# A change to a kernel

A Trainium2 kernel in raw Bass. Each change is traced through the code before it is run; then its result is given, and at the end why.

## The inputs

From the reference program:

~~~python
kernel_name = 'mk_cond_seq_d2_seqx_r8_58cd03'
~~~

The reference program's inputs, by name, type and shape:

~~~text
x: float32 [2, 512, 128]
cond_1024: float32 [2, 128]
L0_cond_ln1_g: float32 [128]
L0_cond_ln1_b: float32 [128]
L0_cond_ln2_g: float32 [128]
L0_cond_ln2_b: float32 [128]
L0_cond_ada_w: float32 [128, 768]
L0_cond_ada_b: float32 [768]
L0_cond_grid_wq: float32 [128, 128]
L0_cond_grid_wk: float32 [128, 128]
L0_cond_grid_wv: float32 [128, 128]
L0_cond_grid_wo: float32 [128, 128]
L0_cond_reg_wq: float32 [128, 128]
L0_cond_reg_wk: float32 [128, 128]
L0_cond_reg_wv: float32 [128, 128]
L0_cond_reg_wo: float32 [128, 128]
L0_cond_ent_wq: float32 [128, 128]
L0_cond_ent_wk: float32 [128, 128]
L0_cond_ent_wv: float32 [128, 128]
L0_cond_ent_wo: float32 [128, 128]
L0_cond_sem_wq: float32 [128, 128]
L0_cond_sem_wk: float32 [128, 128]
L0_cond_sem_wv: float32 [128, 128]
L0_cond_sem_wo: float32 [128, 128]
L0_cond_fus_wg: float32 [512, 4]
L0_cond_fus_bg: float32 [4]
L0_cond_fus_wo: float32 [128, 128]
L0_cond_ffn_w1: float32 [128, 512]
L0_cond_ffn_w2: float32 [512, 128]
L0_cond_ffn_w3: float32 [128, 512]
L1_cond_norm_g: float32 [128]
L1_cond_norm_b: float32 [128]
L1_cond_Wq: float32 [128, 128]
L1_cond_bq: float32 [128]
L1_cond_Wk: float32 [128, 128]
L1_cond_bk: float32 [128]
L1_cond_Wv: float32 [128, 128]
L1_cond_bv: float32 [128]
L1_cond_emb_W: float32 [128, 256]
L1_cond_emb_b: float32 [256]
L1_cond_sn_g: float32 [128]
L1_cond_sn_b: float32 [128]
L1_cond_out_W: float32 [128, 128]
L1_cond_out_b: float32 [128]
~~~

## The kernel

This version passes the check below. Parts that the changes do not touch are left out, as marked.

~~~python
from contextlib import ExitStack
import concourse.bass as bass
from concourse import mybir
F32 = mybir.dt.float32
BF16 = mybir.dt.bfloat16
ALU = mybir.AluOpType
ACT = mybir.ActivationFunctionType
AX = mybir.AxisListType
P = 128
B, S, D = 2, 512, 128
T = B * S
NT = T // P
QT = S // P
H, DH = 16, 8
G = 4
NG = H // G
F = 512
FT = F // P
SCALE = 1.0 / DH ** 0.5
TERMS = 6
DATA = TERMS * DH
MROW = 64
OUTS = 16 * 2 * 3
LOADS = 16 * (2 + 1)
ROWS = MROW + 3 * G
STEPS = 2 * B * NG
VW = 32
WARM = 20
LOOPED = STEPS // 4 - 1
C_GAIN, C_BIAS, C_NG, C_NB, C_BK, C_COND, C_ADA, C_END = 0, 3, 6, 7, 8, 9, 11, 17
A_W, A_GW, A_ID, A_HM, A_LM, A_END = 17, 17 + 768, 17 + 1024, 17 + 1152, 17 + 1280, 17 + 1304
R_G, R_BQ, R_BV, R_OB, R_COND, R_FB, R_END = 0, 256, 384, 512, 640, 896, 900
W_WO, W_FWO, W_FWG, W_W1, W_W3, W_W2, W_QV, W_K, W_OUT, W_END = (
    0, 512, 640, 656, 1168, 1680, 2192, 2448, 2576, 2704)
def program(nc, x, pk_a, pk_b, pk_c, rows, cst_bf, stk_c, stk_o, out):
    ctx = ExitStack()
    with ctx:
        def sb(name, shape, dt=F32):
            return ctx.enter_context(nc.sbuf_tensor(name, shape, dt))
        def sem(name):
            return ctx.enter_context(nc.semaphore(name))
        qk_dram = [[nc.dram_tensor(f"qk_{t}{s}", [B * NG, G, DH, TERMS, S], BF16).ap() for s in "kq"] for t in "gs"]
        x_sb = sb("x_sb", [P, NT, D])
        pa = sb("pa", [P, A_END])
        wb = sb("wb", [P, 1536])
        wc = sb("wc", [P, W_END])
        rw = sb("rw", [P, R_END])
        cb = sb("cb", [P, 2 * P], BF16)
        stk = sb("stk", [ROWS, 4, 2, G, S], BF16)
        nxb = sb("nx", [P, B, S])
        nxs = sb("nxs", [P, B, S])
        vc = sb("vc", [P, 2, B * NG, QT, G * DH])
        vb = sb("vb", [P, 4, QT, G, VW])
        prod = sb("prod", [P, 5 * NT * D])
        parts_mem = sb("parts", [P, 4, 3, B, S], BF16)
        kv = sb("kv", [P, 5, 2, NT, D])
        ql = sb("ql", [P, 2, NT, D])
        o_sb = sb("o_sb", [P, 2, QT, B * NG + 1, G * DH])
        oev = sb("oev", [P, S])
        mneg = sb("mneg", [P, 2, G * QT])
# ... lines 61 to 82 left out
        pv = prod[:, :].rearrange("p (n t d) -> p n t d", n=5, t=NT)
        o_loc = pv[:, 1:4:2]
        woT_sb = oev[:, :].rearrange("p (i c) -> p i c", i=4)
        ident = pa[:, A_ID:A_ID + P]
        hmask = pa[:, A_HM:A_HM + P]
        lmask = pa[:, A_LM:A_LM + 3 * NT]
        ident_b, diag_b = cb[:, 0:P], cb[:, P:2 * P]
        oT_sb = kvf[:, 0:2048].rearrange("p (n i c) -> p n i c", n=QT, i=4)
        xh = kvf[:, 2048:3072].rearrange("p (t d) -> p t d", t=NT)
        nT = kvf[:, 3072:4096].rearrange("p (b s) -> p b s", b=B)
        th = kvf[:, 4096:5120].rearrange("p (n s) -> p n s", n=2)
        hv = kvf[:, 5120:6144].rearrange("p (n s) -> p n s", n=2)
        q_sb = kvf[:, 6144:7168].rearrange("p (t d) -> p t d", t=NT)
        v_sb = kvf[:, 7168:8192].rearrange("p (t d) -> p t d", t=NT)
        ctx_sb = kvf[:, 8192:8448].rearrange("p (b d) -> p b d", b=B)
        kx = kvf[:, 8448:9472].rearrange("p (b s) -> p b s", b=B)
        u_sb = a_buf.rearrange("p n g s -> p (n g s)").rearrange("p (f b s) -> p f b s", f=FT, b=B)
        kt_sb = prod[:, 0:1024].rearrange("p (t d) -> p t d", t=NT)
        qT_sb = prod[:, 1024:2048].rearrange("p (b s) -> p b s", b=B)
        hT = prod[:, 2048:3072].rearrange("p (b s) -> p b s", b=B)
        t4 = prod[:, 3072:4096].rearrange("p (b s) -> p b s", b=B)
        xgb = prod[:, 4096:5120].rearrange("p (t d) -> p t d", t=NT)
        rowmx = ql[:, 0].rearrange("p t d -> p (t d)")
        gate = rowmx[:, 0:32].rearrange("p (k j c) -> p k j c", k=NT // 2, j=2)
        gate_r = rowmx[:, 32:48].rearrange("p (k n j) -> p k n j", k=NT // 2, n=2)
        gate_3 = rowmx[:, 48:80].rearrange("p (k j c) -> p k j c", k=NT // 2, j=2)
        qmx = rowmx[:, 96:224].rearrange("p (b c) -> p b c", b=B)
        qsm = rowmx[:, 224:352].rearrange("p (b c) -> p b c", b=B)
        ksm = rowmx[:, 352:368].rearrange("p (b c) -> p b c", b=B)
        cgb = rowmx[:, 368:624].rearrange("p (b d) -> p b d", b=B)
        cgh = rowmx[:, 624:880].rearrange("p (b d) -> p b d", b=B)
        OUT_BANKS = ((0, 1, 7), (2, 3, 4), (0, 1, 7), (0, 1, 7))
        OW = D + 4
        LAST = ((0, 1, 7), (2, 3, 4))
        ps = ctx.enter_context(nc.psum_tensor("ps", [P, 8, 512], F32))
        def bank(i):
            return ps[:, i, :]
        names = """warm_in warmed x0_in x1_in pa_in wqk_in wb_in wo_in wc_in rw_in cst_in grid0_out sem0_out grid1_out sem1_out kv_moved out_done
          dve_chain act_chain gp_chain tanh_c siluT silb_ready ada_mm gr_mm ga_ready gr_ready var1 rstd1 xh1_ready xT1
          nx_ready nxs_ready qk_mm part1 resid1 part2 part3 tok_mm tok_act ones_set
          primed s_ready s_max split_step m_split mt_ready mt_evac st_ready st_free a_free o_evac ot_ready o_norm o_rec
          loc_scores loc_max loc_soft loc_exp loc_sum loc_inv loc_out
          woT woT_sb fold_mm fold_sb oT oT_sb p_mm logits gate_exp x1_step
          var2 rstd2 xh2_ready xT2 nx2 h_mm h_tanh h_v u_ready y_mm x2_done
          var3 rstd3 xh3_ready xT3 nx3 qv_mm k_mm q_max qv_ready q_exp k_max k_exp kt_mm kt_sb ctx_mm ctx_sb qT qT_sb
          yl_mm var4 rstd4 xh4_ready xT4 h4 h4_tanh u4 z_mm o_ready gb_ready""".split()
        sm = {n: sem(n) for n in names}
        load_done = [sem(f"load_done{u}") for u in range(4)]
        v_done = [sem(f"v_done{u}") for u in range(4)]
        m_done = [sem(f"m_done{u}") for u in range(4)]
        def chainer(eng, s):
            count = [0]
            def link(ins):
                count[0] += 1
                ins.then_inc(s, 1)
                eng.wait_ge(s, count[0])
            return link
        block = ctx.enter_context(nc.Block())
        qk_out = [[sm["grid0_out"], sm["grid1_out"]], [sm["sem0_out"], sm["sem1_out"]]]
        @block.sync
        def _(sp):
# ... lines 144 to 156 left out
            def parts_out(i):
                b, n = i // 4, i % 4
                ty, side = n // 2, n % 2
                dst = qk_dram[ty][side].rearrange("(b g) h d j q -> b (g h d) j q", b=B)[b]
                runs = ((5, 1, 0), (3, 2, 0), (0, 3, 0)) if side else ((0, 3, 0), (3, 2, 1), (5, 1, 2))
                for k, (j0, c, first) in enumerate(runs):
                    sp.wait_ge(sm[f"part{k + 1}"], i + 1)
                    src = parts_mem[:, n, first:first + (c if side else 1), b, :]
                    sp.dma_start(dst[:, j0:j0 + c, :], src if side else src.broadcast_to([P, c, S])) \
                        .then_inc(qk_out[ty][b], 16)
            def load(u, bg):
                for side in range(2):
                    src = qk_dram[u % 2][side].rearrange("n h d j q -> n (d j) h q")
                    sp.dma_start(stk[0:DATA, u, side, :, :], src[bass.ds(bg, 1)].rearrange("o r h q -> (o r) h q")) \
                        .then_inc(load_done[u], 16)
                sp.dma_start(stk[MROW:ROWS, u, 1, :, :].rearrange("r h q -> r (h q)"), stk_o[:, G * S:2 * G * S]) \
                    .then_inc(load_done[u], 16)
            def max_rows(step, u):
                sp.wait_ge(sm["mt_evac"], step + 1)
                sp.dma_start(stk[MROW:ROWS, u, 1, :, :],
                             mrow[:, u % 2, :].unsqueeze(1).broadcast_to([3 * G, G, S])).then_inc(m_done[u], 16)
            def neighbours():
                sp.wait_ge(sm["tok_act"], 3 * NT)
                for slot, to, at, edge, tile_to, tile_at in ((0, 1, 0, 0, 1, 0), (2, 0, 1, P - 1, 0, 1)):
                    far = P - 1 - edge
                    end = (NT - 1) * (edge > 0)
                    for dst, src in ((kv[to:to + P - 1, slot], kv[at:at + P - 1, 1]),
                                     (kv[edge:edge + 1, slot, :, tile_to:tile_to + NT - 1],
                                      kv[far:far + 1, 1, :, tile_at:tile_at + NT - 1]),
                                     (kv[edge:edge + 1, slot, :, end], kv[edge:edge + 1, 1, :, end])):
                        sp.dma_start(dst, src).then_inc(sm["kv_moved"], 16)
            for i in range(3):
                parts_out(i)
# ... lines 190 to 201 left out
            for ty in range(2):
                sp.wait_ge(qk_out[ty][1], OUTS)
            def steps(it, last):
                for u in range(4):
                    n = 4 * it + u
                    if not (last and u == 3):
                        max_rows(n + 1, (u + 1) % 4)
                    if not last:
                        sp.wait_ge(sm["a_free"], 2 + 4 * (n + 1))
                        load(u, 2 * (it + 1) + u // 2)
# ... lines 212 to 220 left out
        def _(gp):
            link = chainer(gp, sm["gp_chain"])
            link(gp.memset(mhalf[:, :], -0.5))
            def inv_std(k, eps, t0, t1, var, ready):
                gp.wait_ge(*var)
                link(gp.tensor_scalar(rstd[:, k, t0:t1], mv[:, k, t0:t1, 1], eps, None, ALU.add))
                gp.tensor_tensor(rstd[:, k, t0:t1], rstd[:, k, t0:t1], mhalf[:, t0:t1], ALU.pow).then_inc(ready, 1)
# ... lines 228 to 234 left out
            def spread_v(u, bg):
                gp.tensor_copy(vb[:, u, :, :, 0:DH].rearrange("p k h (o c) -> p o k h c", o=1),
                               vc[:, u % 2, bass.ds(bg, 1)].rearrange("p o k (h c) -> p o k h c", h=G)).then_inc(v_done[u], 1)
# ... lines 238 to 272 left out
            for a in range(2):
                o8 = o_loc[:, a].rearrange("p t (h d) -> p (t h) d", d=DH)
                ins = gp.tensor_tensor(o8, o8, lsm[:, a, :].unsqueeze(2).broadcast_to([P, NT * H, DH]), ALU.mult)
            ins.then_inc(sm["loc_out"], 1)
            gp.wait_ge(sm["rw_in"], 16)
            cond = rw[:, R_COND:R_COND + 256].rearrange("p (b d) -> p b d", b=B)
# ... lines 279 to 290 left out
        def max_evac(act, step, par):
            act.wait_ge(sm["mt_ready"], step + 1)
            act.activation(mrow[:, par, :], bank(7)[0:3 * G, 0:S // 2].bitcast(BF16), ACT.Copy).then_inc(sm["mt_evac"], 1)
        @block.scalar
        def _(act):
# ... lines 296 to 327 left out
            for j in range(NT, 3 * NT):
                act.wait_ge(sm["tok_mm"], j + 1)
                src = bank(2 + j % 4)
                if j < 2 * NT:
                    dst = kv[:, 1:4:2, :, j - NT, :]
                    act.activation(dst, src.rearrange("p (n a d) -> p n a d", n=2, a=2), ACT.Copy).then_inc(sm["tok_act"], 1)
                else:
                    act.activation(kv[:, 4, :, j - 2 * NT, :], src[:, 0:256].rearrange("p (a d) -> p a d", a=2), ACT.Copy) \
                        .then_inc(sm["tok_act"], 1)
                if j == 15:
                    max_evac(act, 0, 0)
            def o_evac(n):
                act.wait_ge(sm["a_free"], 4 * n + 2)
                act.wait_ge(sm["ot_ready"], n + 1)
                act.activation(oev[:, :], bank(6), ACT.Copy).then_inc(sm["o_evac"], 1)
            def steps(it, last):
                for u in range(4):
                    n = 4 * it + u
                    for kt in range(QT):
                        act.wait_ge(sm["a_free"], 4 * n + kt + 1)
                        for p in range(2):
                            act.wait_ge(sm["st_ready"], 8 * n + 2 * kt + p + 1)
                            act.activation(a_buf[:, kt % 2, 2 * p:2 * p + 2, :], ps[:, 2 + 2 * p:4 + 2 * p, :], ACT.Exp) \
                                .then_inc(sm["st_free"], 1)
                            if kt == 0 and p == 1:
                                o_evac(n)
                            if kt == 2 and p == 0 and not (last and u == 3):
                                max_evac(act, n + 1, (u + 1) % 2)
                        if last and u == 0 and kt == 1:
                            act.wait_ge(sm["loc_soft"], 1)
                            act.activation(ls[:, :], ls[:, :], ACT.Exp).then_inc(sm["loc_exp"], 1)
            def gate_exp(k):
                act.wait_ge(sm["logits"], k + 1)
                act.activation(gate[:, k], gate[:, k], ACT.Exp).then_inc(sm["gate_exp"], 1)
            act.wait_ge(sm["grid1_out"], OUTS)
            act.wait_ge(sm["sem1_out"], OUTS)
# ... lines 364 to 366 left out
            steps(LOOPED, True)
            o_evac(STEPS)
            def nx2(b):
                act.wait_ge(sm["xT2"], b + 1)
                act.activation(nT[:, b, :], bank((5, 0)[b]), ACT.Identity, scale=ga[:, 1, b:b + 1],
                               bias=ba[:, 1, b:b + 1]).then_inc(sm["nx2"], 1)
            def h_tanh(b, f):
                n = FT * b + f
                act.wait_ge(sm["h_mm"], n + 1)
                if n >= 2:
                    act.wait_ge(sm["h_v"], n - 1)
                act.activation(th[:, n % 2], bank(2 + 2 * (n % 2)), ACT.Tanh, scale=0.5).then_inc(sm["h_tanh"], 1)
            def nx3(b):
                act.wait_ge(sm["xT3"], b + 1)
                act.activation(nT[:, b, :], bank(LAST[b][0]), ACT.Identity, scale=pa[:, C_NG:C_NG + 1],
                               bias=pa[:, C_NB:C_NB + 1]).then_inc(sm["nx3"], 1)
            def k_exp(b):
                act.wait_ge(sm["k_max"], b + 1)
                act.activation(kx[:, b, :], bank(LAST[b][2]), ACT.Exp, bias=ksm[:, b, 2:3],
                               accum_out=ksm[:, b, 3:4]).then_inc(sm["k_exp"], 1)
            def q_exp(b):
                act.wait_ge(sm["q_max"], b + 1)
                qb = q_sb[:, QT * b:QT * (b + 1), :]
                act.activation(qb, qb, ACT.Exp).then_inc(sm["q_exp"], 1)
            def k_copy(b):
                act.wait_ge(sm["kt_mm"], b + 1)
                act.activation(kt_sb[:, QT * b:QT * (b + 1), :], bank(LAST[b][2]).rearrange("p (t d) -> p t d", t=QT),
                               ACT.Copy).then_inc(sm["kt_sb"], 1)
            def q_copy(b):
                act.wait_ge(sm["qT"], b + 1)
                act.activation(qT_sb[:, b, :], bank(LAST[b][0]), ACT.Copy).then_inc(sm["qT_sb"], 1)
            def h4(b):
                act.wait_ge(sm["xT4"], b + 1)
                act.activation(hT[:, b, :], bank(LAST[b][0]), ACT.Identity, scale=ga[:, 2, b:b + 1],
                               bias=ba[:, 2, b:b + 1]).then_inc(sm["h4"], 1)
                act.wait_ge(sm["h4"], b + 1)
                act.activation(t4[:, b, :], hT[:, b, :], ACT.Tanh, scale=0.5).then_inc(sm["h4_tanh"], 1)
            def o_copy(t):
                act.wait_ge(sm["oT"], t + 1)
                act.activation(oT_sb[:, t % QT], bank(5 + t % 2).rearrange("p (i c) -> p i c", i=4), ACT.Copy) \
                    .then_inc(sm["oT_sb"], 1)
            for t in range(QT):
                o_copy(t)
            gate_exp(0)
            o_copy(4)
            gate_exp(1)
            for t in range(5, NT):
                o_copy(t)
            gate_exp(2)
            nx2(0)
            h_tanh(0, 0)
            h_tanh(0, 1)
            gate_exp(3)
            h_tanh(0, 2)
            h_tanh(0, 3)
            nx2(1)
            h_tanh(1, 0)
            h_tanh(1, 1)
            nx3(0)
            h_tanh(1, 2)
            k_exp(0)
            q_exp(0)
            h_tanh(1, 3)
            k_copy(0)
            q_copy(0)
            nx3(1)
            k_exp(1)
            q_exp(1)
            h4(0)
            k_copy(1)
            q_copy(1)
            h4(1)
        @block.vector
        def _(dve):
            link = chainer(dve, sm["dve_chain"])
            def stats(k, t, src):
                link(dve.bn_stats(bst[:, t, :], src))
                return dve.bn_aggr(mv[:, k, t, :], bst[:, t, :])
            def normalise(k, t, dst, src):
                return dve.tensor_scalar(dst, src, mv[:, k, t, 0:1], rstd[:, k, t:t + 1], ALU.subtract, ALU.mult)
            dve.memset(parts_mem[:, 0, 0, 0, :], 0.0).then_inc(sm["warm_in"], 1)
            for b in range(B):
# ... lines 449 to 479 left out
            for i in range(9):
                if i < 8:
                    b, n = i // 4, i % 4
                    dve.wait_ge(sm["part1"], i + 1)
                    if i >= 3:
                        dve.wait_ge(sm["part3"], i - 2)
                    dve.scalar_tensor_tensor(resid[i % 3], bank(4 + n), SCALE if n % 2 else 1.0, parts_mem[:, n, 0, b, :],
                                             ALU.mult, ALU.subtract).then_inc(sm["resid1"], 1)
                if i >= 1:
# ... lines 489 to 493 left out
            def row_max(step, r, par):
                dve.wait_ge(sm["s_ready"], 16 * step + r + 1)
                dve.tensor_reduce(mneg[:, par, r:r + 1], bank(r % 2), AX.X, ALU.max, negate=True) \
                    .then_inc(sm["s_max"], 1)
            def split(step, par, k):
                m = mneg[:, par, :].rearrange("p (h q) -> p q h", h=G)
                r = mres[:, par, :].rearrange("p (h q) -> p q h", h=G)
                if k == 0:
                    dve.wait_ge(sm["s_max"], 16 * (step + 1))
                else:
                    dve.wait_ge(sm["split_step"], 4 * step + k)
                if k == 0:
                    dve.tensor_copy(mprt[:, par, :, 0, :], m).then_inc(sm["split_step"], 1)
                elif k == 1:
                    dve.tensor_tensor(r, m, mprt[:, par, :, 0, :], ALU.subtract).then_inc(sm["split_step"], 1)
                elif k == 2:
                    dve.tensor_copy(mprt[:, par, :, 1, :], r).then_inc(sm["split_step"], 1)
                elif k == 3:
                    dve.tensor_tensor(r, r, mprt[:, par, :, 1, :], ALU.subtract).then_inc(sm["split_step"], 1)
                else:
                    dve.tensor_copy(mprt[:, par, :, 2, :], r).then_inc(sm["m_split"], 1)
            def o_inv(n):
                t7 = bank(7).rearrange("p (n c) -> p n c", c=VW)
                dve.wait_ge(sm["ot_ready"], n + 2)
                dve.reciprocal(orec[:, :].unsqueeze(2), t7[:, :, DH:DH + 1]).then_inc(sm["o_rec"], 1)
            def o_norm(n, ty, slot):
                t4d = bank(7).rearrange("p (q h c) -> p q h c", q=QT, c=VW)
                dve.wait_ge(sm["o_rec"], n + 1)
                dst = o_sb[:, ty, :, bass.ds(slot, 1), :].rearrange("p q o (h d) -> p q (o h) d", d=DH)
                inv = orec[:, :].rearrange("p (q h) -> p q h", q=QT).unsqueeze(3).broadcast_to([P, QT, G, DH])
                dve.tensor_tensor(dst, t4d[:, :, :, 0:DH], inv, ALU.mult).then_inc(sm["o_norm"], 1)
            def fold():
                dve.wait_ge(sm["fold_mm"], 1)
                for i, n, bk in ((0, 3, 6), (3, 1, 7)):
                    src = bank(bk)[:, 0:n * (D + 4)].rearrange("p (i c) -> p i c", i=n)
                    for b in range(B):
                        dve.tensor_tensor(wop[:, b, i:i + n, 0:D], src[:, :, 0:D],
                                          gr[:, b:b + 1, 0:D].broadcast_to([P, n, D]), ALU.mult)
                    ins = dve.tensor_copy(wop[:, :, i:i + n, D:D + 4],
                                          src[:, :, D:D + 4].unsqueeze(1).broadcast_to([P, B, n, 4]))
                ins.then_inc(sm["fold_sb"], 1)
                dve.wait_ge(sm["fold_sb"], 1)
                dve.memset(bank(6), 1.0).then_inc(sm["primed"], 1)
            for step in range(2):
                for r in range(4 * G):
                    row_max(step, r, step)
                    if step == 1 and r < 5:
                        split(0, 0, r)
                    if step == 0 and r == 8:
                        fold()
            def steps(it, last):
                for u in range(4):
                    n = 4 * it + u
                    ahead = not (last and u >= 2)
                    for kt in range(QT):
                        for r in range(4 * kt, 4 * kt + 4):
                            if ahead:
                                row_max(n + 2, r, u % 2)
                            if r < 5 and not (last and u == 3):
                                split(n + 1, (u + 1) % 2, r)
                            if r == 4:
                                o_inv(n)
                            if r == 5:
                                o_norm(n, (u + 1) % 2, 2 * it + (u + 1) // 2)
                            if last and (u, r) in ((0, 11), (0, 15), (1, 3), (1, 7)):
                                c = NT * H // 4 * (2 * u + (r % 8 == 7 or r == 15))
                                dve.wait_ge(sm["loc_sum"], 1)
                                dve.reciprocal(lsm[:, :, c:c + NT * H // 4], lsm[:, :, c:c + NT * H // 4]) \
                                    .then_inc(sm["loc_inv"], 1)
            def gate_logits(k):
                g, g3 = gate[:, k], gate_3[:, k]
                b0, _, b3 = OUT_BANKS[k]
                dve.wait_ge(sm["p_mm"], 2 * (k + 1))
                first3 = ps[:, b0:b0 + 2, 0:3 * OW].rearrange("p j (i c) -> p j c i", i=3)
                fourth = bank(b3)[:, 0:2 * OW].rearrange("p (j c) -> p j c", j=2)
                dve.tensor_reduce(g, first3[:, :, D:OW, :], AX.X, ALU.add)
                link(dve.tensor_tensor(g3, fourth[:, :, D:OW], rw[:, R_FB:R_FB + 4].unsqueeze(1).broadcast_to([P, 2, 4]),
                                       ALU.add))
                link(dve.tensor_tensor(g, g, g3, ALU.add))
                link(dve.tensor_reduce(gate_r[:, k, 0], g, AX.X, ALU.max))
                dve.tensor_tensor(g, g, gate_r[:, k, 0].unsqueeze(2).broadcast_to([P, 2, 4]), ALU.subtract) \
                    .then_inc(sm["logits"], 1)
            def x1_pair(k):
                g = gate[:, k]
                dve.wait_ge(sm["gate_exp"], k + 1)
                link(dve.tensor_reduce(gate_r[:, k, 1], g, AX.X, ALU.add))
                link(dve.reciprocal(gate_r[:, k, 1], gate_r[:, k, 1]))
                link(dve.tensor_tensor(g, g, gate_r[:, k, 1].unsqueeze(2).broadcast_to([P, 2, 4]), ALU.mult))
                for m in range(8):
                    j, i = m % 2, m // 2
                    t = 2 * k + j
                    if m >= 2:
                        dve.wait_ge(sm["x1_step"], 8 * k + m - 1)
                    src = bank(OUT_BANKS[k][j])[:, OW * i:OW * i + D] if i < 3 else \
                        bank(OUT_BANKS[k][2])[:, OW * j:OW * j + D]
                    dve.scalar_tensor_tensor(x_sb[:, t, :], src, g[:, j, i:i + 1], x_sb[:, t, :], ALU.mult, ALU.add) \
                        .then_inc(sm["x1_step"], 1)
            def norm_stats(k, b, src, ready):
                for t in range(QT):
                    ins = dve.bn_stats(bst[:, QT * b + t, :], src[:, t, :])
                link(ins)
                for t in range(QT):
                    ins = dve.bn_aggr(mv[:, k, QT * b + t, :], bst[:, QT * b + t, :])
                ins.then_inc(ready, 1)
            def xhat(k, b, src, var, inv, ready):
                dve.wait_ge(inv, b + 1)
                dve.wait_ge(var, b + 1)
                for t in range(QT):
                    normalise(k, QT * b + t, xh[:, QT * b + t, :], src[:, t, :]).then_inc(ready, 1)
            def tiles(b):
                return x_sb[:, QT * b:QT * (b + 1), :]
            def stats2(b):
                dve.wait_ge(sm["x1_step"], 16 * (b + 1))
                norm_stats(1, b, tiles(b), sm["var2"])
            def xh2(b):
                xhat(1, b, tiles(b), sm["var2"], sm["rstd2"], sm["xh2_ready"])
# ... lines 610 to 615 left out
            steps(LOOPED, True)
            o_inv(STEPS)
            o_norm(STEPS, 1, B * NG)
            def ffn(b, f):
                n = FT * b + f
                dve.wait_ge(sm["h_tanh"], n + 1)
                dve.scalar_tensor_tensor(hv[:, n % 2], th[:, n % 2], 1.0, bank(2 + 2 * (n % 2)), ALU.add, ALU.mult) \
                    .then_inc(sm["h_v"], 1)
                dve.wait_ge(sm["h_v"], n + 1)
                dve.tensor_tensor(u_sb[:, f, b, :], hv[:, n % 2], bank(3 + 2 * (n % 2)), ALU.mult).then_inc(sm["u_ready"], 1)
            def x2(b):
                dve.wait_ge(sm["y_mm"], b + 1)
                hb = xh[:, QT * b:QT * (b + 1), :]
                link(dve.tensor_tensor(hb, bank(6).rearrange("p (t d) -> p t d", t=QT),
                                       gr[:, b:b + 1, D:2 * D].broadcast_to([P, QT, D]), ALU.mult))
                dve.tensor_tensor(tiles(b), tiles(b), hb, ALU.add).then_inc(sm["x2_done"], 1)
                dve.wait_ge(sm["x2_done"], b + 1)
                norm_stats(2, b, tiles(b), sm["var3"])
            def xh3(b):
                xhat(2, b, tiles(b), sm["var3"], sm["rstd3"], sm["xh3_ready"])
            def k_max(b):
                k = ksm[:, b, :]
                dve.wait_ge(sm["k_mm"], b + 1)
                link(dve.tensor_reduce(k[:, 0:1], bank(LAST[b][2]), AX.X, ALU.max))
                link(dve.tensor_tensor(k[:, 1:2], k[:, 0:1], pa[:, C_BK:C_BK + 1], ALU.add))
                dve.tensor_tensor(k[:, 2:3], pa[:, C_BK:C_BK + 1], k[:, 1:2], ALU.subtract).then_inc(sm["k_max"], 1)
            def heads(b):
                return q_sb[:, QT * b:QT * (b + 1), :].rearrange("p t (h d) -> p (t h) d", d=DH)
            def q_max(b):
                dve.wait_ge(sm["qv_mm"], b + 1)
                x0 = LAST[b][0]
                qv = ps[:, x0:x0 + 2, :].rearrange("p n (t c) -> p (n t) c", t=2)
                link(dve.tensor_tensor(q_sb[:, QT * b:QT * (b + 1), :], qv[:, :, 0:D],
                                       rw[:, R_BQ:R_BQ + P].unsqueeze(1).broadcast_to([P, QT, D]), ALU.add))
                link(dve.tensor_reduce(qmx[:, b, :], heads(b), AX.X, ALU.max))
                dve.tensor_tensor(heads(b), heads(b), qmx[:, b, :].unsqueeze(2).broadcast_to([P, QT * H, DH]), ALU.subtract) \
                    .then_inc(sm["q_max"], 1)
                dve.tensor_tensor(v_sb[:, QT * b:QT * (b + 1), :], qv[:, :, D:2 * D],
                                  rw[:, R_BV:R_BV + P].unsqueeze(1).broadcast_to([P, QT, D]), ALU.add) \
                    .then_inc(sm["qv_ready"], 1)
            def q_sums(b):
                dve.wait_ge(sm["q_exp"], b + 1)
                link(dve.tensor_reduce(qsm[:, b, :], heads(b), AX.X, ALU.add))
                link(dve.reciprocal(qsm[:, b, :], qsm[:, b, :]))
            def context(b):
                dve.wait_ge(sm["k_exp"], b + 1)
                link(dve.reciprocal(ksm[:, b, 4:5], ksm[:, b, 3:4]))
                dve.wait_ge(sm["ctx_mm"], b + 1)
                dve.scalar_tensor_tensor(ctx_sb[:, b, :], bank(LAST[b][1])[:, 0:D], ksm[:, b, 4:5], hmask, ALU.mult, ALU.mult) \
                    .then_inc(sm["ctx_sb"], 1)
            def stats4(b):
                dve.wait_ge(sm["yl_mm"], b + 1)
                yb = xh[:, QT * b:QT * (b + 1), :]
                link(dve.tensor_tensor(yb.rearrange("p t (h d) -> p (t h) d", d=DH),
                                       bank(LAST[b][2]).rearrange("p (g d) -> p g d", d=DH),
                                       qsm[:, b, :].unsqueeze(2).broadcast_to([P, QT * H, DH]), ALU.mult))
                norm_stats(3, b, yb, sm["var4"])
            def xh4(b):
                xhat(3, b, xh[:, QT * b:QT * (b + 1), :], sm["var4"], sm["rstd4"], sm["xh4_ready"])
            def silu4(b):
                dve.wait_ge(sm["h4_tanh"], b + 1)
                dve.scalar_tensor_tensor(t4[:, b, :], t4[:, b, :], 1.0, hT[:, b, :], ALU.add, ALU.mult) \
                    .then_inc(sm["u4"], 1)
            def result(b):
                dve.wait_ge(sm["z_mm"], b + 1)
                dve.wait_ge(sm["gb_ready"], b + 1)
                hb = xh[:, QT * b:QT * (b + 1), :]
                link(dve.tensor_tensor(hb, bank(LAST[b][1]).rearrange("p (t d) -> p t d", t=QT),
                                       cgh[:, b:b + 1, :].broadcast_to([P, QT, D]), ALU.mult))
                dve.tensor_tensor(tiles(b), hb, xgb[:, QT * b:QT * (b + 1), :], ALU.add).then_inc(sm["o_ready"], 1)
            gate_logits(0)
            gate_logits(1)
            x1_pair(0)
            x1_pair(1)
            stats2(0)
            gate_logits(2)
            xh2(0)
            x1_pair(2)
            ffn(0, 0)
            ffn(0, 1)
            gate_logits(3)
            ffn(0, 2)
            ffn(0, 3)
            x1_pair(3)
            stats2(1)
            xh2(1)
            x2(0)
            ffn(1, 0)
            ffn(1, 1)
            xh3(0)
            ffn(1, 2)
            k_max(0)
            q_max(0)
            ffn(1, 3)
            q_sums(0)
            x2(1)
            context(0)
            xh3(1)
            stats4(0)
            k_max(1)
            xh4(0)
            q_max(1)
            silu4(0)
            q_sums(1)
            result(0)
            context(1)
# ... lines 722 to 725 left out
        def ffn_out(pe, b):
            pe.wait_ge(sm["u_ready"], FT * (b + 1))
            if b > 0:
                pe.wait_ge(sm["x2_done"], b)
            for t in range(QT):
                for f in range(FT):
                    ins = pe.matmul(bank(6)[:, P * t:P * (t + 1)], u_sb[:, f, b, P * t:P * (t + 1)],
                                    wc[:, W_W2 + P * f:W_W2 + P * (f + 1)], start=f == 0, stop=f == FT - 1)
            ins.then_inc(sm["y_mm"], 1)
        @block.tensor
        def _(pe):
            pe.sem_inc(sm["ot_ready"], 1)
# ... lines 738 to 747 left out
            ins.then_inc(sm["ada_mm"], 1)
            def transposes(bk, src, dst, ready, base):
                for t in range(QT):
                    pe.wait_ge(ready, base + t + 1)
                    ins = pe.transpose(bank(bk)[:, P * t:P * (t + 1)], src[:, base + t, :], ident)
                ins.then_inc(dst, 1)
            for b in range(B):
# ... lines 755 to 759 left out
            def qk_product(i):
                b, n = i // 4, i % 4
                pe.wait_ge(sm["nx_ready"], b + 1)
                if i >= 4:
                    pe.wait_ge(sm["resid1"], i - 3)
                pe.matmul(bank(4 + n), wb[:, P * n:P * (n + 1)], nxb[:, b, :], start=True, stop=True).then_inc(sm["qk_mm"], 1)
# ... lines 766 to 784 left out
            def token_unit(k):
                if k < 24:
                    token_product(4 + k // 2, (k % 2,))
                else:
                    token_product(k - 8, (0,))
# ... lines 790 to 798 left out
            def wo_transposes():
                pe.wait_ge(sm["wo_in"], 16)
                for i in range(4):
                    ins = pe.transpose(bank(7)[:, P * i:P * (i + 1)], wc[:, W_WO + P * i:W_WO + P * (i + 1)], ident)
                ins.then_inc(sm["woT"], 1)
            def fold():
                pe.wait_ge(sm["woT_sb"], 1)
                for i in range(4):
                    dst = bank(6 + i // 3)[:, (D + 4) * (i % 3):(D + 4) * (i % 3 + 1)]
                    pe.matmul(dst[:, 0:D], woT_sb[:, i, :], wc[:, W_FWO:W_FWO + D], start=True, stop=True)
                    ins = pe.matmul(dst[:, D:D + 4], woT_sb[:, i, :], wc[:, W_FWG + 4 * i:W_FWG + 4 * (i + 1)],
                                    start=True, stop=True)
                ins.then_inc(sm["fold_mm"], 1)
            def score(u, r, step):
                h, q = r // QT, r % QT
                dst = bank(r % 2)
                if step is not None:
                    pe.wait_ge(sm["s_max"], 16 * step + r - 1)
                ins = pe.matmul(dst, stk[:, u, 1, h, P * q:P * (q + 1)], stk[:, u, 0, h, :], start=True, stop=u % 2 == 1)
                if u % 2 == 0:
                    ins = pe.matmul(dst[:, P * q:P * (q + 1)], ident_b, diag_b, start=False, stop=True)
                ins.then_inc(sm["s_ready"], 1)
            def score_t(u, kt, h, step):
                if h % 2 == 0:
                    pe.wait_ge(sm["st_free"], 8 * step + 2 * kt + h // 2 + 1)
                dst = bank(2 + h)
                ins = pe.matmul(dst, stk[:, u, 0, h, P * kt:P * (kt + 1)], stk[:, u, 1, h, :], start=True, stop=u % 2 == 1)
                if u % 2 == 0:
                    ins = pe.matmul(dst[:, P * kt:P * (kt + 1)], ident_b, diag_b, start=False, stop=True)
                if h % 2 == 1:
                    ins.then_inc(sm["st_ready"], 1)
            def weighted(u, kt, step, half):
                if half == 0:
                    pe.wait_ge(sm["st_free"], 2 + 8 * step + 2 * kt + 2)
                    if kt == 0:
                        pe.wait_ge(sm["o_evac"], step + 1)
                q = slice(S // 2 * half, S // 2 * (half + 1))
                for h in range(G):
                    ins = pe.matmul(bank(6)[VW * h:VW * (h + 1), q], vb[:, u, kt, h, :],
                                    a_buf[:, kt % 2, h, q], start=kt == 0 and half == 0, stop=kt == QT - 1 and half == 1)
                if half == 1:
                    ins.then_inc(sm["a_free"], 1)
            def o_back(n):
                pe.wait_ge(sm["mt_evac"], n + 1)
                pe.wait_ge(sm["o_evac"], n + 1)
                for q in range(QT):
                    ins = pe.transpose(bank(7)[:, P * q:P * (q + 1)], oev[:, P * q:P * (q + 1)], ident)
                ins.then_inc(sm["ot_ready"], 1)
            def max_t(step, par, normed):
                pe.wait_ge(sm["m_split"], step + 1)
                if normed is not None:
                    pe.wait_ge(sm["o_norm"], normed)
                for q in range(QT):
                    ins = pe.transpose(bank(7)[0:3 * G, P // 2 * q:P // 2 * (q + 1)].bitcast(BF16),
                                       mprt[:, par, q].rearrange("p c h -> p (c h)"), ident_b)
                ins.then_inc(sm["mt_ready"], 1)
            pe.wait_ge(sm["cst_in"], 48)
            pe.wait_ge(sm["nxs_ready"], 2)
            pe.wait_ge(sm["gr_ready"], 1)
            for step in range(2):
                pe.wait_ge(load_done[step], LOADS)
                for r in range(4 * G):
                    score(step, r, step if 16 * step + r >= 2 else None)
                    token_unit(16 * step + r)
                    if step == 0 and r == 3:
                        wo_transposes()
                    if step == 0 and r == 7:
                        fold()
                    if step == 1 and r == 8:
                        pe.wait_ge(sm["fold_sb"], 1)
                        max_t(0, 0, None)
            pe.wait_ge(m_done[0], 16)
            pe.wait_ge(sm["tok_act"], 4 * NT)
            for h in range(G):
                score_t(0, 0, h, 0)
            def steps(it, last):
                for u in range(4):
                    n = 4 * it + u
                    ahead = not (last and u >= 2)
                    w = (u + 2) % 4
                    for kt in range(QT):
                        if kt == 0 and ahead:
                            pe.wait_ge(load_done[w], LOADS * (it + 1 + (u >= 2)))
                        more = not (last and u == 3 and kt == 3)
                        if kt == 3 and more:
                            pe.wait_ge(m_done[(u + 1) % 4], 16 * (it + 1 + (u == 3)))
                        def st(h):
                            if more and kt < 3:
                                score_t(u, kt + 1, h, n)
                            elif more:
                                score_t((u + 1) % 4, 0, h, n + 1)
                        def s(i):
                            if ahead:
                                score(w, 4 * kt + i, n + 2)
                        s(0)
                        st(0)
                        st(1)
                        s(1)
                        if kt == 0:
                            pe.wait_ge(v_done[u], it + 1)
                        weighted(u, kt, n, 0)
                        if kt == 1 and not (last and u == 3):
                            max_t(n + 1, (u + 1) % 2, n + 1)
                        s(2)
                        st(2)
                        st(3)
                        s(3)
                        weighted(u, kt, n, 1)
                        if kt == 0:
                            o_back(n)
            with pe.Fori(0, LOOPED) as it:
                steps(it, False)
            steps(LOOPED, True)
            def out_t(t):
                b, q = t // QT, t % QT
                if t == 0:
                    pe.wait_ge(sm["loc_out"], 1)
                elif t == 1:
                    pe.wait_ge(sm["o_evac"], STEPS + 1)
                else:
                    pe.wait_ge(sm["oT_sb"], t - 1)
                if t == QT:
                    pe.wait_ge(sm["o_norm"], STEPS + 1)
                def tile(ty):
                    first = b * NG + 1
                    return o_sb[:, ty, q, first:first + NG, :].rearrange("p g c -> p (g c)")
                srcs = [tile(0), o_loc[:, 0, t, :], o_loc[:, 1, t, :], tile(1)]
                for i, src in enumerate(srcs):
                    ins = pe.transpose(bank(5 + t % 2)[:, P * i:P * (i + 1)], src, ident)
                ins.then_inc(sm["oT"], 1)
            def out_product(t):
                k, j = t // 2, t % 2
                pe.wait_ge(sm["oT_sb"], t + 1)
                if k == 0:
                    pe.wait_ge(sm["s_max"], 16 * STEPS)
                    pe.wait_ge(sm["o_norm"], STEPS + 1)
                elif k >= 2:
                    pe.wait_ge(sm["x1_step"], 8 if k == 2 else 24)
                for i in range(4):
                    bk, c = (OUT_BANKS[k][j], OW * i) if i < 3 else (OUT_BANKS[k][2], OW * j)
                    ins = pe.matmul(bank(bk)[:, c:c + OW], oT_sb[:, t % QT, i, :], wop[:, t // QT, i, :],
                                    start=True, stop=True)
                ins.then_inc(sm["p_mm"], 1)
            def h_products(b, f):
                n = FT * b + f
                pe.wait_ge(sm["nx2"], b + 1)
                if n >= 2:
                    pe.wait_ge(sm["u_ready"], n - 1)
                for k, w in enumerate((W_W1, W_W3)):
                    ins = pe.matmul(bank(2 + 2 * (n % 2) + k), wc[:, w + P * f:w + P * (f + 1)], nT[:, b, :],
                                    start=True, stop=True)
                ins.then_inc(sm["h_mm"], 1)
            def kqv(b):
                x0, x1, x2 = LAST[b]
                pe.wait_ge(sm["nx3"], b + 1)
                pe.wait_ge(sm["nx2"], B)
                pe.matmul(bank(x2), wc[:, W_K:W_K + D], nT[:, b, :], start=True, stop=True).then_inc(sm["k_mm"], 1)
                for t in range(QT):
                    ins = pe.matmul(ps[:, x0 + t // 2, 256 * (t % 2):256 * (t % 2 + 1)], nT[:, b, P * t:P * (t + 1)],
                                    wc[:, W_QV:W_QV + 256], start=True, stop=True)
                ins.then_inc(sm["qv_mm"], 1)
            def k_back(b):
                pe.wait_ge(sm["k_exp"], b + 1)
                for t in range(QT):
                    ins = pe.transpose(bank(LAST[b][2])[:, P * t:P * (t + 1)], kx[:, b, P * t:P * (t + 1)], ident)
                ins.then_inc(sm["kt_mm"], 1)
            def q_back(b):
                pe.wait_ge(sm["q_exp"], b + 1)
                pe.wait_ge(sm["qv_ready"], b + 1)
                for t in range(QT):
                    ins = pe.transpose(bank(LAST[b][0])[:, P * t:P * (t + 1)], q_sb[:, QT * b + t, :], ident)
                ins.then_inc(sm["qT"], 1)
            def context(b):
                pe.wait_ge(sm["kt_sb"], b + 1)
                pe.wait_ge(sm["qv_ready"], b + 1)
                for t in range(QT):
                    ins = pe.matmul(bank(LAST[b][1])[:, 0:D], kt_sb[:, QT * b + t, :], v_sb[:, QT * b + t, :],
                                    start=t == 0, stop=t == QT - 1)
                ins.then_inc(sm["ctx_mm"], 1)
            def linear_out(b):
                pe.wait_ge(sm["ctx_sb"], b + 1)
                pe.wait_ge(sm["qT_sb"], b + 1)
                for t in range(QT):
                    ins = pe.matmul(bank(LAST[b][2])[:, P * t:P * (t + 1)], qT_sb[:, b, P * t:P * (t + 1)], ctx_sb[:, b, :],
                                    start=True, stop=True)
                ins.then_inc(sm["yl_mm"], 1)
            def last_product(b):
                pe.wait_ge(sm["u4"], b + 1)
                for t in range(QT):
                    ins = pe.matmul(bank(LAST[b][1])[:, P * t:P * (t + 1)], t4[:, b, P * t:P * (t + 1)],
                                    wc[:, W_OUT:W_OUT + D], start=True, stop=True)
                ins.then_inc(sm["z_mm"], 1)
            def xT2(b):
                pe.wait_ge(sm["oT_sb"], NT)
                transposes((5, 0)[b], xh, sm["xT2"], sm["xh2_ready"], QT * b)
            def xT3(b):
                transposes(LAST[b][0], xh, sm["xT3"], sm["xh3_ready"], QT * b)
            def xT4(b):
                transposes(LAST[b][0], xh, sm["xT4"], sm["xh4_ready"], QT * b)
            def keep_warm(bk, n):
                for _ in range(n):
                    pe.matmul(bank(bk)[:, 0:2 * P], ident_b, cb[:, :], start=True, stop=True)
            pe.wait_ge(sm["wc_in"], 16)
            out_t(0)
            out_t(1)
            pe.wait_ge(sm["o_norm"], STEPS)
            for q in range(QT):
                ins = pe.transpose(bank(7)[:, P * q:P * (q + 1)], oev[:, P * q:P * (q + 1)], ident)
            ins.then_inc(sm["ot_ready"], 1)
            out_t(2)
            out_product(0)
            out_t(3)
            out_product(1)
            out_product(2)
            out_t(4)
            out_product(3)
            for t in range(5, NT):
                out_t(t)
            out_product(4)
            out_product(5)
            pe.wait_ge(sm["oT_sb"], NT)
            keep_warm(5, 30)
            xT2(0)
            keep_warm(6, 10)
            h_products(0, 0)
            h_products(0, 1)
            out_product(6)
            out_product(7)
            h_products(0, 2)
            h_products(0, 3)
            keep_warm(6, 18)
            ffn_out(pe, 0)
            xT2(1)
            keep_warm(7, 8)
            h_products(1, 0)
            h_products(1, 1)
            keep_warm(7, 18)
            xT3(0)
            h_products(1, 2)
            kqv(0)
            h_products(1, 3)
            k_back(0)
            pe.wait_ge(sm["x2_done"], 1)
            keep_warm(6, 24)
            ffn_out(pe, 1)
            q_back(0)
            keep_warm(5, 16)
            context(0)
            linear_out(0)
            keep_warm(5, 8)
            xT3(1)
            keep_warm(5, 8)
            kqv(1)
            xT4(0)
            keep_warm(5, 16)
            k_back(1)
            q_back(1)
            keep_warm(5, 8)
            last_product(0)
            context(1)
            keep_warm(5, 8)
            linear_out(1)
            keep_warm(5, 32)
            xT4(1)
            keep_warm(5, 18)
            last_product(1)
def _constants():
    import numpy as np
    bf = mybir.dt.np(BF16)
    tok = np.arange(S)
    tile, at = tok // P, tok % P
    kside = np.zeros((MROW - DATA, S), np.float32)
    qside = np.zeros((MROW - DATA, S), np.float32)
    for t in range(QT):
        s = np.sign(tile - t).astype(np.float32)
        kside[3 * t] = -s * P * (tile - t)
        kside[3 * t + 1] = -s * at
        kside[3 * t + 2] = s
        qside[3 * t] = tile == t
        qside[3 * t + 1] = tile == t
        qside[3 * t + 2] = (tile == t) * at
    stk_c = np.zeros((MROW - DATA, 4, 2, G, S), np.float32)
    for u in (0, 2):
# ... lines 1082 to 1096 left out
    return (np.eye(P, dtype=np.float32), hmask, lmask.reshape(P, 3 * NT), cst_bf.astype(bf),
            stk_c.reshape(MROW - DATA, -1).astype(bf), stk_o.reshape(3 * G, -1).astype(bf))
def kernel(**inputs):
# ... lines 1100 to 1106 left out
    def block(w, j):
        return w[..., P * j:P * (j + 1)]
# ... lines 1109 to 1127 left out
    args = [nc.dram_tensor(k, v.shape, mybir.dt.from_np(v.dtype), kind="ExternalInput").ap() for k, v in arrays.items()]
    args.append(nc.dram_tensor("out", (B, S, D), F32, kind="ExternalOutput").ap())
# ... lines 1130 to 1133 left out
~~~

## The check

Each version is built for the chip and then run in the instruction-level simulator with its race detector on. The run must end, and the outputs must be finite and agree with the reference within bounds. A version can fail by a data race, a semaphore race, a deadlock, NaN or inf, wrong values, a read of memory that it has not written, or a refusal by the build. The simulator fills memory that was never written with NaN and refuses most reads of bytes that still belong to an earlier tile.

## Change 1, to the kernel above

~~~diff
--- before.py
+++ after.py
@@ -32,6 +32,7 @@
 R_G, R_BQ, R_BV, R_OB, R_COND, R_FB, R_END = 0, 256, 384, 512, 640, 896, 900
 W_WO, W_FWO, W_FWG, W_W1, W_W3, W_W2, W_QV, W_K, W_OUT, W_END = (
     0, 512, 640, 656, 1168, 1680, 2192, 2448, 2576, 2704)
+T_AT = (6, 8, 11, 14)
 def program(nc, x, pk_a, pk_b, pk_c, rows, cst_bf, stk_c, stk_o, out):
     ctx = ExitStack()
     with ctx:
@@ -111,7 +112,7 @@
         ksm = rowmx[:, 352:368].rearrange("p (b c) -> p b c", b=B)
         cgb = rowmx[:, 368:624].rearrange("p (b d) -> p b d", b=B)
         cgh = rowmx[:, 624:880].rearrange("p (b d) -> p b d", b=B)
-        OUT_BANKS = ((0, 1, 7), (2, 3, 4), (0, 1, 7), (0, 1, 7))
+        OUT_BANKS = ((0, 1, 4), (2, 3, 7), (0, 1, 6), (0, 1, 7))
         OW = D + 4
         LAST = ((0, 1, 7), (2, 3, 4))
         ps = ctx.enter_context(nc.psum_tensor("ps", [P, 8, 512], F32))
@@ -405,18 +406,17 @@
                 act.wait_ge(sm["oT"], t + 1)
                 act.activation(oT_sb[:, t % QT], bank(5 + t % 2).rearrange("p (i c) -> p i c", i=4), ACT.Copy) \
                     .then_inc(sm["oT_sb"], 1)
-            for t in range(QT):
-                o_copy(t)
             gate_exp(0)
             o_copy(4)
+            o_copy(5)
             gate_exp(1)
-            for t in range(5, NT):
-                o_copy(t)
+            o_copy(6)
+            o_copy(7)
             gate_exp(2)
             nx2(0)
             h_tanh(0, 0)
+            gate_exp(3)
             h_tanh(0, 1)
-            gate_exp(3)
             h_tanh(0, 2)
             h_tanh(0, 3)
             nx2(1)
@@ -555,6 +555,11 @@
                                 o_inv(n)
                             if r == 5:
                                 o_norm(n, (u + 1) % 2, 2 * it + (u + 1) // 2)
+                            if last and u == 3 and r in T_AT:
+                                t = T_AT.index(r)
+                                dve.wait_ge(sm["oT"], t + 1)
+                                dve.tensor_copy(oT_sb[:, t], bank(t % 2).rearrange("p (i c) -> p i c", i=4)) \
+                                    .then_inc(sm["oT_sb"], 1)
                             if last and (u, r) in ((0, 11), (0, 15), (1, 3), (1, 7)):
                                 c = NT * H // 4 * (2 * u + (r % 8 == 7 or r == 15))
                                 dve.wait_ge(sm["loc_sum"], 1)
@@ -692,12 +697,12 @@
             xh2(0)
             x1_pair(2)
             ffn(0, 0)
+            gate_logits(3)
             ffn(0, 1)
-            gate_logits(3)
+            x1_pair(3)
+            stats2(1)
             ffn(0, 2)
             ffn(0, 3)
-            x1_pair(3)
-            stats2(1)
             xh2(1)
             x2(0)
             ffn(1, 0)
@@ -871,6 +876,22 @@
             pe.wait_ge(sm["tok_act"], 4 * NT)
             for h in range(G):
                 score_t(0, 0, h, 0)
+            def out_t(t):
+                b, q = t // QT, t % QT
+                if t == 0:
+                    pe.wait_ge(sm["loc_out"], 1)
+                    pe.wait_ge(sm["s_max"], 16 * STEPS)
+                elif t == QT:
+                    pe.wait_ge(sm["o_norm"], STEPS + 1)
+                elif t not in (1, QT + 1):
+                    pe.wait_ge(sm["oT_sb"], t - 1)
+                def tile(ty):
+                    first = b * NG + 1
+                    return o_sb[:, ty, q, first:first + NG, :].rearrange("p g c -> p (g c)")
+                srcs = [tile(0), o_loc[:, 0, t, :], o_loc[:, 1, t, :], tile(1)]
+                for i, src in enumerate(srcs):
+                    ins = pe.transpose(bank(t % 2 + 5 * b)[:, P * i:P * (i + 1)], src, ident)
+                ins.then_inc(sm["oT"], 1)
             def steps(it, last):
                 for u in range(4):
                     n = 4 * it + u
@@ -890,6 +911,8 @@
                         def s(i):
                             if ahead:
                                 score(w, 4 * kt + i, n + 2)
+                            elif u == 3 and 4 * kt + i in T_AT:
+                                out_t(T_AT.index(4 * kt + i))
                         s(0)
                         st(0)
                         st(1)
@@ -909,28 +932,10 @@
             with pe.Fori(0, LOOPED) as it:
                 steps(it, False)
             steps(LOOPED, True)
-            def out_t(t):
-                b, q = t // QT, t % QT
-                if t == 0:
-                    pe.wait_ge(sm["loc_out"], 1)
-                elif t == 1:
-                    pe.wait_ge(sm["o_evac"], STEPS + 1)
-                else:
-                    pe.wait_ge(sm["oT_sb"], t - 1)
-                if t == QT:
-                    pe.wait_ge(sm["o_norm"], STEPS + 1)
-                def tile(ty):
-                    first = b * NG + 1
-                    return o_sb[:, ty, q, first:first + NG, :].rearrange("p g c -> p (g c)")
-                srcs = [tile(0), o_loc[:, 0, t, :], o_loc[:, 1, t, :], tile(1)]
-                for i, src in enumerate(srcs):
-                    ins = pe.transpose(bank(5 + t % 2)[:, P * i:P * (i + 1)], src, ident)
-                ins.then_inc(sm["oT"], 1)
             def out_product(t):
                 k, j = t // 2, t % 2
-                pe.wait_ge(sm["oT_sb"], t + 1)
-                if k == 0:
-                    pe.wait_ge(sm["s_max"], 16 * STEPS)
+                pe.wait_ge(sm["oT_sb"], (QT, QT, NT, NT)[k])
+                if k == 1:
                     pe.wait_ge(sm["o_norm"], STEPS + 1)
                 elif k >= 2:
                     pe.wait_ge(sm["x1_step"], 8 if k == 2 else 24)
@@ -999,31 +1004,27 @@
                 for _ in range(n):
                     pe.matmul(bank(bk)[:, 0:2 * P], ident_b, cb[:, :], start=True, stop=True)
             pe.wait_ge(sm["wc_in"], 16)
-            out_t(0)
-            out_t(1)
+            for t in range(2):
+                out_product(t)
             pe.wait_ge(sm["o_norm"], STEPS)
+            pe.wait_ge(sm["o_evac"], STEPS + 1)
             for q in range(QT):
                 ins = pe.transpose(bank(7)[:, P * q:P * (q + 1)], oev[:, P * q:P * (q + 1)], ident)
             ins.then_inc(sm["ot_ready"], 1)
-            out_t(2)
-            out_product(0)
-            out_t(3)
-            out_product(1)
-            out_product(2)
-            out_t(4)
-            out_product(3)
-            for t in range(5, NT):
+            for t in range(2, QT):
+                out_product(t)
+            for t in range(QT, NT):
                 out_t(t)
             out_product(4)
             out_product(5)
             pe.wait_ge(sm["oT_sb"], NT)
             keep_warm(5, 30)
             xT2(0)
-            keep_warm(6, 10)
+            keep_warm(7, 10)
             h_products(0, 0)
-            h_products(0, 1)
             out_product(6)
             out_product(7)
+            h_products(0, 1)
             h_products(0, 2)
             h_products(0, 3)
             keep_warm(6, 18)
~~~

### Trace

1. Hunks in order.
 - `T_AT = (6, 8, 11, 14)` is new.
 - `OUT_BANKS` becomes (0,1,4), (2,3,7), (0,1,6), (0,1,7).
 - ACT loses `o_copy(0..3)`; `o_copy(5)` goes ahead of `gate_exp(1)`; `gate_exp(3)` goes ahead of `h_tanh(0, 1)`.
 - DVE copies bank t%2 into `oT_sb[:, t]` in the last u=3, waiting on `oT` and incrementing `oT_sb`.
 - DVE moves `gate_logits(3)`, `x1_pair(3)` and `stats2(1)` earlier.
 - PE `out_t` moves above `steps`, with new waits and banks `t % 2 + 5 * b`; `s(i)` calls it at u=3.
 - `out_product` has new waits (`oT_sb`, `o_norm`).
 - The PE tail is reordered: `o_evac` wait moved, `keep_warm(7, 10)`, `h_products(0, 1)` after `out_product(7)`.

2. Trips. STEPS = 2·2·4 = 16 and LOOPED = 3, so the last u=3 is n=15. `ahead` is false only for u=2,3 of that call, so `elif u == 3` fires only there: r=6 (kt 1, i 2), r=8 (kt 2, i 0), r=11 (kt 2, i 3), r=14 (kt 3, i 2). DVE tests the same r. Names: `out_t` is defined before `steps` runs, `T_AT` is global, and `oT_sb` exists.

3. Banks 0/1 for `out_t(0..3)`: are the scores still being read? The last score is for step 15, issued at u=1. `out_t(0)` waits `s_max` >= 256 = 16·16, every `row_max`. `out_t(1)` follows on the same queue. `out_t(2)` rewrites bank 0 after `oT_sb` >= 1, the DVE copy of bank 0; `out_t(3)` rewrites bank 1 after >= 2. While DVE reads one bank, PE writes the other. No collision.

4. Sources of `out_t(0..3)`. `tile(ty)` for b=0 reads slots 1..4, steps 0..7, written by `o_norm(1..8)`. PE waited `o_norm` >= 15 in `max_t(15, ...)` at u=2. `o_norm(15)` writes slot 8, which is disjoint. `o_loc` needs `loc_out` >= 1, which `out_t(0)` waits for.

5. Does the DVE write to `oT_sb` destroy `kv` still in use? `oT_sb` is kvf 0:2048, kv slot 0 (2·8·128 = 2048 floats). `oT` >= 1 comes after PE waited `loc_out`, the end of gp's local work. The intervening gp lines are left out, but the final gp multiply that signals is printed, and the earlier ACT copy was gated through the same signal.

6. Can `loc_out` be too late, giving a cycle? DVE gives `loc_inv` at (0,11), (0,15), (1,3), (1,7), all before u=3, and ACT gives `loc_exp` in u=0. At u=3 DVE waits `ot_ready` >= 17 for `o_inv(15)`; PE issues `o_back(15)` at kt=0, before `out_t(0)` at kt=1. The gp order between is not printed; nothing printed makes gp wait on PE's last step beyond buffers of earlier steps. No printed cycle.

7. `oT_sb` now has increments from two engines. Could a wait be met by the wrong ones? DVE supplies 1..4. ACT's `o_copy(4)` waits `oT` >= 5, and `out_t(4)` follows `out_product(0)` on PE, which waited `oT_sb` >= 4. So every ACT increment follows all four DVE ones. Waits at 1, 2, 4 are met only by DVE; 5, 6, 8 by ACT in its order.

8. Pair 0: `out_product(0)` waits 4, writing banks 0/4; `out_product(1)` banks 1/4. Bank 4 was a `score_t` bank; the last `weighted` waits `st_free` >= 2+120+6+2 = 130, the two initial plus 128 Exps. Bank 7 is no longer in pair 0, so dropping its `o_norm` wait is sound. `gate_logits` and `x1_pair` take their banks from `OUT_BANKS`, and c = 132·j matches the readers.

9. Final `oev` transposes: bank 7 must be free and `oev` filled. `o_norm` >= 16 frees bank 7 from `o_norm(15)`, and `o_back(15)` had waited `mt_evac` >= 16. The wait removed from `out_t(1)` reappears as `o_evac` >= 17. The increment makes `ot_ready` 18, which `o_inv(16)` awaits.
 Pair 1 then writes banks 2, 3, 7 after `o_norm` >= 17; banks 2, 3 are free by `st_free` 130.

10. `out_t(4..7)`: banks 5, 6, 5, 6; `o_copy` reads `bank(5 + t % 2)`, the same. Bank 5 is free by `st_free`, bank 6 by `o_evac` 17. `out_t(6)` waits 5 and `out_t(7)` waits 6, each the copy of the bank it overwrites. `o_copy(4)` overwrites `oT_sb[0]`: `out_product(0..3)` precede `out_t(4)`, and the Trainium skill's tensor engine page says matmuls complete in program order, so `oT` >= 5 covers those reads. Slot 8 type 1 has `o_norm` 17.

11. Pair 2 uses bank 6 as fourth: `oT_sb` >= 8 includes `o_copy(7)`'s read of bank 6; `x1_step` >= 8 frees banks 0/1.
 Pair 3 waits 24, so pair 2 has been read before banks 0/1 are rewritten, and the later `keep_warm(6, 18)` and `ffn_out` come after that wait too.

12. Is `keep_warm(7, 10)` over live pair-1 data? `x1_pair(1)` reads bank 7 at m=6,7. PE reaches it after `xT2(0)`, needing `xh2_ready`; DVE's `stats2(0)` waited `x1_step` >= 16 before that. Bank 7 is dead then. Leaving bank 6 here would have hit pair 2, so the move is needed. `out_product(6)` follows on PE.

13. `h_products(0, 0)` writes banks 2, 3 after `nx2` >= 1, itself after pair 1. `h_products(0, 1)` writes 4, 5: bank 4 was read by `x1_pair(0)`, and bank 5 by `nx2(0)`. Both closed. `xT2(1)` writes bank 0 after `xh2(1)`, behind `stats2(1)`'s `x1_step` >= 32; `keep_warm(7, 8)` is covered likewise.

14. Tail deadlock walk.
 - `gate_exp(0)` needs `p_mm` 2: out products 0, 1 precede any `o_copy`. Then `o_copy(4)`, `o_copy(5)` need `out_t(4)`, `out_t(5)`, which have no further ACT need. `gate_exp(1)` needs `p_mm` 4, already issued on PE.
 - `out_t(6)`, `out_t(7)` need copies 4, 5. `out_product(4)` needs 8 and `x1_step` 8, from `gate_exp(0)`.
 - DVE: `x1_pair(2)` precedes `ffn(0, 0)`, so 24 arrives without `h_tanh`. `ffn(0, 0)` needs `h_tanh` 1 from `h_products(0, 0)`. `gate_logits(3)` needs `p_mm` 8, next on PE. ACT `gate_exp(3)` follows `h_tanh(0, 0)`; then `h_mm` 2 and `h_tanh` 2 release `ffn(0, 1)`; `x1_pair(3)` has `gate_exp` 4. `h_products(0, 2)` needs `u_ready` 1, done; `h_products(0, 3)` needs 2, from `ffn(0, 1)`. No cycle.

15. Same-engine neighbours and legality. The DVE `tensor_copy` reads one fp32 PSUM operand and writes fp32 SBUF, shapes [128,4,128] on both sides, both rules satisfied. `stats2(1)` touches `bst`/`mv` tiles 4..7, x_sb tiles after 32; the ffn ops around it use th, hv, u_sb. fp32 transposes go to banks with no open accumulation group; `weighted`'s group lies in bank 6, untouched until after `o_evac` 17.

16. Forecast: no fault found. The riskiest new access is `out_t(0)` overwriting bank 0 inside the step loop with the DVE copy into old `kv`; `pe.wait_ge(sm["s_max"], 16 * STEPS)` and the `loc_out` wait close it. The residual doubt is the unprinted gp order before `loc_out`. The version is expected to pass.

Verdict before the run: it passes the check (chance of passing: 89 in 100).

### Result

The version passed the check.

## Why change 1 passed

A near version failed with a data race:

~~~text
RaceCondition: Single-core race (core 0)
READ(oev) without proper synchronization with prior op WRITE(oev) which is Activation instruction #214, but this READ is only synchronized with Activation instructions through #213.
Prior Instruction I-822 : ACT Activation wait:S[ot_ready]>=17 out=[dt.float32@oev_set:[[512, 128], [1, 512]]] in=[dt.float32@ps_set+3072:[[4096, 128], [1, 512]], 0, 1, 0] func=ActivationFunctionType.Copy  update:S[o_evac]++1
[cut]
~~~

From that version to this one:

~~~diff
--- before.py
+++ after.py
@@ -1008,4 +1008,5 @@
                 out_product(t)
             pe.wait_ge(sm["o_norm"], STEPS)
+            pe.wait_ge(sm["o_evac"], STEPS + 1)
             for q in range(QT):
                 ins = pe.transpose(bank(7)[:, P * q:P * (q + 1)], oev[:, P * q:P * (q + 1)], ident)
~~~

The place most easily broken is the last read of `oev`. ACT's final `o_evac(STEPS)` copies bank 6 into `oev`, and the PE transposes then read `oev[:, P * q:P * (q + 1)]`. Before the change that order came from `out_t(1)`, which held `pe.wait_ge(sm["o_evac"], STEPS + 1)` and stood ahead of the transposes. The change moves `out_t(0)` to `out_t(3)` into the step loop and drops that wait from `out_t`, since `out_t(1)` now writes bank 1 and runs before the last evacuation.

`pe.wait_ge(sm["o_norm"], STEPS)` does not replace it: that is the DVE's work on the previous output. The new line `pe.wait_ge(sm["o_evac"], STEPS + 1)` before the transposes does.

The near version lacks only that line. Its message names ACT's write of `oev`, with `wait:S[ot_ready]>=17` and `update:S[o_evac]++1`. With n = 16, `o_evac(n)` waits `ot_ready` for n + 1 = 17, so this is the last copy. The reader is cut from the message; it is likely the transposes just after the differing line. The rule comes from the code and the message: a reader on another engine needs a wait that covers the writer's instruction, and here it is the one that counts the writer's own increment. The same wait also holds back `out_t(5)` and `out_t(7)`, which write bank 6, the source of that copy.

On a chip. No chip run of this version is shown, and a pass in the simulator leaves that open.

The trace in hindsight. The forecast was right. Step 9 decided it: it saw the wait taken from `out_t(1)` and found it again before the transposes. The last step ranked `out_t(0)` as the riskiest access; the near run shows that dropping the `oev` wait breaks the kernel.

Step 13 is true but leaves a wait unnamed: "bank 4 was read by `x1_pair(0)`, and bank 5 by `nx2(0)`. Both closed." `h_products(0, 1)` has n = 1 and writes banks 2 + 2 = 4 and 5, so the banks are right, and `nx2` >= 1 covers bank 5; the bank 4 closure rests on `x1_step` >= 8, which the step does not quote.

Steps 5 and 6 rested on left-out gp lines; the pass settles in the simulator that no race or deadlock arises there.

To carry over. When a block that holds a cross-engine wait is moved earlier or loses that wait, list the later reads and writes on the same queue that relied on it, and check that a wait that covers the other engine's instruction still precedes each.
